# A change to a kernel

A Trainium2 kernel in raw Bass. Each change is traced through the code before it is run; then its result is given, and at the end why.

## The kernel

This version passes the check below. Parts that the changes do not touch are left out, as marked.

~~~python
import math
from contextlib import ExitStack
import numpy as np
import concourse.bass as bass
from concourse import mybir
F32 = mybir.dt.float32
F32R = mybir.dt.float32r
BF16 = mybir.dt.bfloat16
ALU = mybir.AluOpType
ACT = mybir.ActivationFunctionType
X = mybir.AxisListType.X
P = 128
EPS = 1e-5
BANK = 512
ds = bass.ds
def stepper(engine, semaphore, base=0):
    count = [base]
    def step(instruction):
        instruction.then_inc(semaphore, 1)
        count[0] += 1
        engine.wait_ge(semaphore, count[0])
    return step
def wait_first(engine, semaphore, value):
    engine.wait_ge(semaphore, value)
    engine.nop(nofuse=True)
def sbuf(nc, ctx, name, shape, dt=F32):
    return ctx.enter_context(nc.sbuf_tensor(name, shape, dt))
class Core:
    def __init__(self, nc, ctx, dram):
        self.nc, self.ctx, self.dram = nc, ctx, dram
        self.B, self.T, self.C = dram["x"].shape
        self.tiles = self.B * self.T // P
        self.per_batch = self.T // P
        self.x = sbuf(nc, ctx, "residual", [P, self.tiles, self.C])
        self.ident = sbuf(nc, ctx, "identity", [P, P])
        self.minus_half = sbuf(nc, ctx, "minus_half", [P, self.tiles])
        self.arena = sbuf(nc, ctx, "arena", [P, 8 * self.T])
        self.ps = ctx.enter_context(nc.psum_tensor("ps", [P, 8, BANK], F32))
def prefetch(sp, loads):
    for dst, src, arrived in loads:
        sp.dma_start(dst, src).then_inc(arrived, 16)
def semaphore(core, name):
    return core.ctx.enter_context(core.nc.semaphore(name))
class Norm:
    def __init__(self, core, ctx, name, n, groups=1):
        self.core, self.n = core, n
        self.stats = sbuf(core.nc, ctx, name + "_stats", [P, n * groups, 6])
        self.moments = sbuf(core.nc, ctx, name + "_moments", [P, n * groups, 2])
        self.rstd = sbuf(core.nc, ctx, name + "_rstd", [P, n * groups])
        self.counted = semaphore(core, name + "_stats_done")
        self.ready = semaphore(core, name + "_moments_ready")
        self.shifted = semaphore(core, name + "_variance_shifted")
        self.inverse = semaphore(core, name + "_rstd_ready")
def norm_moments(norm, dve, rows, use, group=0):
    for t in range(norm.n):
        ins = dve.bn_stats(norm.stats[:, group * norm.n + t, :], rows(t))
    ins.then_inc(norm.counted, 1)
    wait_first(dve, norm.counted, use + 1)
    for t in range(norm.n):
        ins = dve.bn_aggr(norm.moments[:, group * norm.n + t, :], norm.stats[:, group * norm.n + t, :])
    ins.then_inc(norm.ready, 1)
def norm_rstd(norm, pool, use, group=0):
    columns = slice(group * norm.n, (group + 1) * norm.n)
    wait_first(pool, norm.ready, use + 1)
    pool.tensor_scalar(norm.rstd[:, columns], norm.moments[:, columns, 1], EPS, None, ALU.add).then_inc(norm.shifted, 1)
    pool.wait_ge(norm.shifted, use + 1)
    pool.tensor_tensor(norm.rstd[:, columns], norm.rstd[:, columns], norm.core.minus_half[:, 0:norm.n],
                       ALU.pow).then_inc(norm.inverse, 1)
def norm_wait(norm, dve, use):
    dve.wait_ge(norm.inverse, use + 1)
    dve.wait_ge(norm.ready, use + 1)
def norm_rows(norm, dve, out, rows, t):
    return dve.tensor_scalar(out, rows, norm.moments[:, t, 0:1], norm.rstd[:, t:t + 1], ALU.subtract, ALU.mult)
def norm_tile(norm, engine, out, rows, tile):
    column = lambda v: v.rearrange("p o c -> p (o c)")
    return engine.tensor_scalar(out, column(rows[:, ds(tile, 1), :]), column(norm.moments[:, ds(tile, 1), 0:1]),
                                norm.rstd[:, ds(tile, 1)], ALU.subtract, ALU.mult)
# ... lines 78 to 112 stand in the diff
        with nc.Block() as block:
            @block.sync
            def _(sp):
                rows = d["x"].rearrange("b (t p) c -> p b t c", p=P)
                for b in range(B):
# ... lines 118 to 139 stand in the diff
                def make_u(b):
                    norm_wait(x_norm, dve, b)
# ... lines 142 to 281 stand in the diff
    PAIRS = GROUP * PB
    STEPS = HALVES * PB
    PT = 4
# ... lines 285 to 291 stand in the diff
    jobs_at = [range(cut[k], cut[k + 1]) for k in range(SPLIT)] + [range(0, 1), range(1, 3), range(3, 5), range(5, EARLY)]
    def sequence(u):
        order = []
        for k in range(STEPS):
            if u + (1 if k < SPLIT else 2) < UNITS:
                order += [("max", j) for j in jobs_at[k]]
            if k == SPLIT and u + 1 < UNITS:
                order.append(("shift", 0))
# ... lines 300 to 310 left out
    PER_UNIT = len(sequence(1))
    TURN = {job: taken[1, job] - PER_UNIT for job in sequence(1)}
    def turn_of(u, odd, job):
        if isinstance(u, int):
            return taken[u, job], taken[u, job] % NAT_BUFS
# ... lines 316 to 325 stand in the diff
        mx = sb("maxima", [P, PAIRS])
        neg_rest = sb("neg_max_rest", [PAIRS, P])
# ... lines 328 to 335 stand in the diff
        s_psum, s_free = semaphore(core, "scores_by_key"), semaphore(core, "scores_free")
# ... lines 337 to 344 stand in the diff
                for j in range(1, RING * TURNS + 1):
                    unit(i * (RING * TURNS) + j, i * TURNS + j // RING, j % RING, j % 2)
            for u in range(UNITS - RING, UNITS):
                unit(u, u // RING, u % RING, u % 2)
        def ahead(turn, r, n):
            return turn + (r + n) // RING, (r + n) % RING
        def exists(u):
            return not isinstance(u, int) or u < UNITS
        def starts(u):
# ... lines 354 to 369 stand in the diff
                for side in range(2):
                    row = HALF * side + NAT_ROWS + part
                    sp.dma_start(qst[row:row + 1, r, :, :].rearrange("p h (t q) -> p (h t) q", q=P),
                                 neg_parts[side * PAIRS // 2:(side + 1) * PAIRS // 2, part, :]).then_inc(shift_in[r], 16)
# ... lines 374 to 395 stand in the diff
                    for j in range(1, RING * TURNS + 1):
                        unit(i * (RING * TURNS) + j, i * TURNS + j // RING, j % RING, j % 2)
                for u in range(UNITS - RING, UNITS):
# ... lines 399 to 414 stand in the diff
                    taken_by(turn)
                    p, t, half = j // (2 * PB), j // 2 % PB, j % 2
                    bank = NAT + 2 * buf
                    nc.vector.tensor_reduce(mx_half[:, own, half, :, p * PB + t, :], ps[:, bank:bank + 2, :],
                                            X, ALU.max).then_inc(nat_max, 1)
                def join_halves(own, last):
                    dve.wait_ge(nat_max, last + 1 + NAT0)
                    flat = lambda half: mx_half[:, own, half].rearrange("p x j o -> p (x j o)")
                    nc.vector.tensor_tensor(mx[:], flat(0), flat(1), ALU.max).then_inc(mx_ready, 1)
                def split_maxima(u, sent, turn, buf):
# ... lines 425 to 428 left out
                    nc.vector.tensor_scalar(neg_parts[:, 0, :], m, -1.0, None, ALU.mult).then_inc(shift, 1)
                    dve.wait_ge(shift, u * PARTS + 1)
                    nc.vector.scalar_tensor_tensor(neg_rest[:], m, -1.0, neg_parts[:, 0, :],
                                                   ALU.mult, ALU.subtract).then_inc(nat_max, 1)
                    dve.wait_ge(nat_max, turn + 1 + NAT0)
                    nc.vector.tensor_copy(neg_parts[:, 1, :], neg_rest[:]).then_inc(shift, 1)
                    dve.wait_ge(shift, u * PARTS + 2)
                    nc.vector.tensor_tensor(neg_parts[:, 2, :], neg_rest[:], neg_parts[:, 1, :], ALU.subtract).then_inc(shift, 1)
                def divide_o(u, half, turn, buf):
# ... lines 438 to 440 left out
                    nc.vector.reciprocal(recip[:, half], o[:, :, :, HEAD:HEAD + 1]).then_inc(norm, 1)
                    dve.wait_ge(norm, m + 1)
                    out = o_units[:, ds(u, 1), half * QT:(half + 1) * QT, :].rearrange("p o t (h d) -> p (o t) h d", d=HEAD)
                    nc.vector.tensor_tensor(out, o[:, :, :, 0:HEAD], recip[:, half].to_broadcast([P, QT, GROUP, HEAD]),
                                            ALU.mult).then_inc(nat_max, 1)
                def unit(u, turn, r, odd):
                    nc.vector.tensor_copy(v1[:, r, :, :, 0:HEAD], v_units[:, ds(u, 1), :, :].rearrange(
                        "p o t (h d) -> p (o t) h d", d=HEAD)).then_inc(v_ready, 1)
                    for k in range(STEPS):
# ... lines 450 to 458 left out
                        if k == LAG and not exists(u + 1):
                            dve.wait_ge(fp4_weights.arrived, 16 * len(fp4_weights.loads))
# ... lines 461 to 465 left out
                join_halves(0, turn_of(-1, 0, ("max", PAIRS - 1))[0])
                maximum(1, 0, *turn_of(-1, 0, ("early", 0)))
                split_maxima(0, None, *turn_of(-1, 0, ("shift", 0)))
                for j in range(1, EARLY):
                    maximum(1, j, *turn_of(-1, 0, ("early", j)))
                units(dve, unit)
                divide_o(UNITS - 1, 1, *turn_of(UNITS, 0, ("o", 1)))
# ... lines 473 to 480 stand in the diff
                        act.wait_ge(nat_psum, before + 1)
                    nc.scalar.copy(oT[:], ps[:, PV, :]).then_inc(oT_out, 1)
                def unit(u, turn, r, odd):
                    for k in range(STEPS):
# ... lines 485 to 490 left out
                        for i, h in enumerate(ORDER):
                            act.wait_ge(s_psum, u * STEPS * GROUP + k * GROUP + i + 1)
                            nc.scalar.activation(probs[:, k % PT, h, :], ps[:, (r + k + i) % S_RING, :], ACT.Exp,
                                                 scale=SCALE).then_inc(s_free, 1)
# ... lines 495 to 497 left out
            def _(pe):
                pe.sem_inc(pv, PV0)
                def free_turn(turn):
                    pe.wait_ge(nat_max, turn + 1)
                def scores_by_query(r, j, turn, buf):
                    p, t, half = j // (2 * PB), j // 2 % PB, j % 2
# ... lines 504 to 513 left out
                def products_with_v(u, r, k):
                    half, kb = divmod(k, PB)
# ... lines 516 to 530 left out
                def unit(u, turn, r, odd):
                    pe.wait_ge(shift_in[r], 16 * 2 * PARTS * (turn + 1))
                    for k in range(STEPS):
                        half, kb = divmod(k, PB)
# ... lines 535 to 540 left out
                        for i, h in enumerate(ORDER):
                            pe.wait_ge(s_free, u * STEPS * GROUP + k * GROUP + i + 1)
                            base, p = rows_of(h)
# ... lines 544 to 573 left out
def attention_out_and_router_phase(core, o_units, w, zH, zL, logits, wrT, rb):
    nc, ps, PB, B, T, C = core.nc, core.ps, core.per_batch, core.B, core.T, core.C
    E = wrT.shape[1]
    OT, OUT, ZT, LOGITS = 0, 2, 4, 6
    with ExitStack() as ctx:
        sb = lambda name, shape, dt=F32: sbuf(core.nc, ctx, name, shape, dt)
# ... lines 580 to 593 left out
        with nc.Block() as block:
            @block.gpsimd
            def _(pool):
# ... lines 597 to 600 left out
                def batch(b, more):
                    if more:
                        gather_o(b + 1)
                    norm_rstd(norm, pool, b)
# ... lines 605 to 607 left out
            def _(dve):
# ... lines 609 to 611 left out
                def add(b):
# ... lines 613 to 615 left out
                def batch(b, more):
# ... lines 617 to 626 left out
                    columns = ds(b * T, T)
# ... lines 628 to 635 left out
            def _(act):
# ... lines 637 to 640 left out
                def batch(b, more):
                    if more:
                        copy_oT(b + 1)
                    act.wait_ge(zT_psum, b + 2)
                    act.wait_ge(lg_psum, b + 1)
                    nc.scalar.copy(zb[:], two(ZT)).then_inc(zb_ready, 1)
                    nc.scalar.copy(zH[:, ds(b * T, T)], two(ZT)).then_inc(zH_done, 1)
# ... lines 648 to 650 left out
            def _(pe):
# ... lines 652 to 665 left out
                def batch(b, more):
                    if more:
                        project_o(b + 1)
                    pe.wait_ge(z_ready, b + 1)
                    pe.wait_ge(zL_done, b + 1)
                    for t in range(PB):
                        ins = nc.tensor.transpose(tile(ZT, t), z[:, t, :], core.ident[:])
                    ins.then_inc(zT_psum, 1)
                    pe.wait_ge(zb_ready, b + 1)
                    pe.wait_ge(lg_done, b + 1)
                    for t in range(PB):
                        ins = nc.tensor.matmul(ps[:, LOGITS, t * E:(t + 1) * E], zb[:, t * P:(t + 1) * P], wrT[:],
                                               start=True, stop=True)
                    ins.then_inc(lg_psum, 1)
                project_o(0)
                batches(pe, batch)
def grouped(sources, dst, low=None):
# ... lines 683 to 685 left out
    for i in range(0, len(sources), per_bank):
        some = sources[i:i + per_bank]
        columns = slice(i * n, (i + len(some)) * n)
# ... lines 689 to 691 left out
    nc, ps = core.nc, core.ps
# ... lines 693 to 696 left out
    for n, (sources, dst, low) in enumerate(jobs):
# ... lines 698 to 742 left out
def route_phase(core, weight, logits):
    nc = core.nc
    E = logits.shape[2]
    with ExitStack() as ctx:
        sb = lambda name, shape, dt=F32: sbuf(core.nc, ctx, name, shape, dt)
        N = core.tiles
        prob, left, best = sb("route_prob", [P, N, E]), sb("route_left", [P, N, E]), sb("route_best", [P, N, 1])
# ... lines 750 to 776 left out
class ExpertWeights:
    def __init__(self, core, raw):
        d, C = core.dram, core.C
        E, I, _ = d["L0_ffn_Wg"].shape
# ... lines 781 to 783 left out
        self.arrived = semaphore(core, "experts_loaded")
        self.wg, self.wu, self.wd = rsb("wg", [P, NE, J, C]), rsb("wu", [P, NE, J, C]), rsb("wd", [P, NE, I])
        self.wr, self.rb, self.w_out = rsb("wr", [E, C]), rsb("rb_rows", [P, E]), rsb("w_out", [P, C])
        loads = []
# ... lines 788 to 795 left out
        self.loads = [(dst, src, self.arrived) for dst, src in loads]
def experts_phase(core, raw, fp4, o_units, later):
    nc, d, ps, C = core.nc, core.dram, core.ps, core.C
    E, I, _ = d["L0_ffn_Wg"].shape
    J = I // P
    NE = E + 1
    CHUNK = BANK
    TC = CHUNK // P
    CHUNKS = core.tiles // TC
    with ExitStack() as ctx:
        sb = lambda name, shape, dt=F32: sbuf(core.nc, ctx, name, shape, dt)
# ... lines 807 to 822 left out
        RING = 3
        gate = sb("silu_gate", [P, RING, CHUNK])
        h = sb("hidden_T", [P, RING, J, CHUNK])
        Y = 6
# ... lines 827 to 890 left out
        d, C = core.dram, core.C
        H, DH = d["L1_attn_lambda_q1"].shape
        rsb = lambda name, shape: sbuf(core.nc, raw, name, shape)
        self.arrived = semaphore(core, "diff_loaded")
        size = 2 * H * C
        self.wq, self.wk, self.wv, self.wo = (core.arena[:, n * size:(n + 1) * size].rearrange("p (n c) -> p n c", c=C) for n in range(4))
        self.scale = rsb("rms_scale_cols", [P, 2])
        self.lams = [rsb(f"lambda_{n}", [H, DH]) for n in ("q1", "k1", "q2", "k2")]
        loads = [(w, d["L1_attn_" + n].rearrange("(n p) d -> p n d", p=P))
                 for w, n in ((self.wq, "Wq"), (self.wk, "Wk"), (self.wv, "Wv"))]
# ... lines 901 to 903 left out
        self.loads = [(dst, src, self.arrived) for dst, src in loads]
def differential_weights(core, raw, MH, ML, WH, WL, nlam):
    nc, d, ps, C = core.nc, core.dram, core.ps, core.C
# ... lines 907 to 910 left out
        sb = lambda name, shape, dt=F32: sbuf(core.nc, ctx, name, shape, dt)
        wq, wk, wv, wo, scale, lams = raw.wq, raw.wk, raw.wv, raw.wo, raw.scale, raw.lams
# ... lines 913 to 976 left out
    nc, ps, PB, B, C = core.nc, core.ps, core.per_batch, core.B, core.C
# ... lines 978 to 982 left out
        batch = lambda v, b: v[:, ds(b, 1), :].rearrange("p o t -> p (o t)")
# ... lines 984 to 1021 left out
def differential_phase(core, raw, fp4):
    nc, d, ps, PB, B, T, C = core.nc, core.dram, core.ps, core.per_batch, core.B, core.T, core.C
    H, DH = d["L1_attn_lambda_q1"].shape
    HALVES = T // BANK
    G = BANK // P
    T_BANK, F, UY, O = 4, 5, 6, 7
    with ExitStack() as ctx:
        sb = lambda name, shape, dt=F32: sbuf(core.nc, ctx, name, shape, dt)
# ... lines 1030 to 1044 left out
        I, J = fp4.I, fp4.J
# ... lines 1046 to 1059 left out
        s_psum, max_ready, s_free = semaphore(core, "diff_scores"), semaphore(core, "diff_maxima"), semaphore(core, "diff_scores_free")
# ... lines 1061 to 1092 left out
        batch = lambda v, b: v[:, ds(b, 1), :].rearrange("p o t -> p (o t)")
# ... lines 1094 to 1502 left out
class Fp4Buffers:
    def __init__(self, core, ctx, name, n):
        new = lambda what, shape: sbuf(core.nc, ctx, f"{name}_{what}", shape)
        self.blocks = n // FP4_BLOCK
        self.scale, self.inverse = new("scale", [P, self.blocks, 1]), new("inverse", [P, self.blocks, 1])
        self.scaled, self.magic = new("scaled", [P, n]), new("magic", [P, n])
# ... lines 1509 to 1526 left out
class Fp4Weights:
    def __init__(self, core, raw):
        d, C = core.dram, core.C
        I = d["L1_ffn_w_gate"].shape[0]
        whole = I // P
        self.arrived = semaphore(core, "fp4_w_in")
        self.w = sbuf(core.nc, raw, "fp4_w", [P, 3, -(-I // P) * P])
        self.n = 3 * -(-I // P) * P
        loads = []
        for n, name in enumerate(("w_gate", "w_up")):
            src = d["L1_ffn_" + name]
            loads.append((self.w[:, n, 0:whole * P].rearrange("p (j c) -> p j c", c=C),
                          src[0:whole * P, :].rearrange("(j p) c -> p j c", p=P)))
            loads.append((self.w[0:I - whole * P, n, whole * P:], src[whole * P:, :]))
        loads.append((self.w[:, 2, 0:I], d["L1_ffn_w_down"]))
        self.loads = [(dst, src, self.arrived) for dst, src in loads]
class Fp4Transposed:
    def __init__(self, core, ctx, weights):
        I = core.dram["L1_ffn_w_gate"].shape[0]
        J = -(-I // P)
        self.I, self.J = I, J
        self.wg, self.wu = sbuf(core.nc, ctx, "fp4_wgT", [P, J * P]), sbuf(core.nc, ctx, "fp4_wuT", [P, J * P])
        self.wd = sbuf(core.nc, ctx, "fp4_wdT", [P, J, core.C])
        self.jobs = []
        for n, tr in enumerate((self.wg[:], self.wu[:], self.wd[:].rearrange("p j c -> p (j c)"))):
            self.jobs += grouped([weights.w[:, n, j * P:(j + 1) * P] for j in range(J)], tr)
def fp4_phase(core, weights, first):
    nc, ps, C = core.nc, core.ps, core.C
    wgT, wuT, wdT, I, J = weights.wg, weights.wu, weights.wd, weights.I, weights.J
    PAD = J * P - I
    G = BANK // P
    GROUPS = (core.tiles - first) // G
    with ExitStack() as ctx:
        sb = lambda name, shape, dt=F32: sbuf(core.nc, ctx, name, shape, dt)
# ... lines 1561 to 1568 left out
        Z, GU, HT, Y = 0, 1, 5, 7
# ... lines 1570 to 1574 left out
        tiles = lambda g: slice(first + g * G, first + (g + 1) * G)
        with nc.Block() as block:
            @block.vector
            def _(dve):
# ... lines 1579 to 1603 left out
                def add(g):
# ... lines 1605 to 1647 left out
                def transpose_h(g, t):
                    n = g * G + t
                    if t == 0:
                        pe.wait_ge(hs, (g + 1) * FP4_STEPS)
                    if n >= 2:
                        pe.wait_ge(hT_free, n - 1)
                    for j in range(J):
                        ins = nc.tensor.transpose(ps[:, HT + t % 2, j * P:(j + 1) * P], h4[:, t, j * P:(j + 1) * P], core.ident[:])
                    ins.then_inc(h_psum, 1)
# ... lines 1657 to 1687 left out
def store_phase(core, out):
    nc = core.nc
    stored = semaphore(core, "x_stored")
    with nc.Block() as block:
        @block.sync
        def _(sp):
            sp.dma_start(out.rearrange("b (t p) c -> p (b t) c", p=P), core.x[:]).then_inc(stored, 16)
            sp.wait_ge(stored, 16)
def program(nc, args, out):
    names = {"x": "L0_attn_x", "ln_gamma": "L0_attn_ln_gamma", "ln_beta": "L0_attn_ln_beta", "w_qkv": "L0_attn_w_qkv",
             "b_qkv": "L0_attn_b_qkv", "w_out": "L0_attn_w_out", "b_out": "L0_attn_b_out"}
    dram = {**args, **{short: args[name] for short, name in names.items()}}
    with ExitStack() as ctx:
        core = Core(nc, ctx, dram)
        diff_weights, fp4_weights = DifferentialWeights(core, ctx), Fp4Weights(core, ctx)
        fp4 = Fp4Transposed(core, ctx, fp4_weights)
        units = core.B * 4
        v_units, o_units = (core.arena[:, n * units * core.per_batch * 32:(n + 1) * units * core.per_batch * 32].rearrange(
# ... lines 1706 to 1715 stand in the diff
        store_phase(core, out)
def kernel(**inputs):
    import numpy as np
    import concourse.bacc as bacc
# ... lines 1720 to 1730 left out
~~~

## The check

Each version is built for the chip and then run in the instruction-level simulator with its race detector on. The run must end, and the outputs must be finite and agree with the reference within bounds. A version can fail by a data race, a semaphore race, a deadlock, NaN or inf, wrong values, a read of memory that it has not written, or a refusal by the build. The simulator fills memory that was never written with NaN and refuses most reads of bytes that still belong to an earlier tile.

## Change 1, to the kernel above

~~~diff
--- before.py
+++ after.py
@@ -78,35 +78,63 @@
 HEAD = 8
 GROUP = 4
 PARTS = 3
-def qkv_phase(core, v_units, q_parts_dram, k_parts_dram, padded_weights):
+SCORE_PRODUCTS = ((0, 0), (1, 0), (2, 0), (0, 1), (1, 1), (0, 2))
+STACK_HALF = 64
+class Stacks:
+    RING = 3
+    LOADS = 2 * (PARTS + len(SCORE_PRODUCTS))
+    def __init__(self, core, ctx, q_parts_dram, k_parts_dram):
+        sb = lambda name, shape, dt=F32: sbuf(core.nc, ctx, name, shape, dt)
+        self.k = sb("k_stacks", [P, self.RING, 2, core.T], BF16)
+        self.q = sb("q_stacks", [P, self.RING, 2, core.T], BF16)
+        self.v1 = sb("v_and_one", [P, self.RING, core.per_batch, GROUP, 32])
+        self.u, self.bo = sb("u", [P, core.tiles, core.C]), sb("b_out_rows", [P, core.C])
+        self.q_parts, self.k_parts = q_parts_dram, k_parts_dram
+        self.kd = k_parts_dram.rearrange("h a d t -> (a d) h t")
+        self.qd = q_parts_dram.rearrange("a h d t -> a d h t")
+        self.stored = semaphore(core, "qk_parts_stored")
+        self.loaded = [semaphore(core, f"stack_loaded{r}") for r in range(self.RING)]
+    def load(self, queue, u, r, side):
+        heads = ds(u * GROUP + 2 * side, 2)
+        base = STACK_HALF * side
+        row = base
+        for n in range(PARTS, 0, -1):
+            queue.dma_start(self.k[row:row + n * HEAD, r, :, :], self.kd[0:n * HEAD, heads]).then_inc(self.loaded[r], 16)
+            row += n * HEAD
+        for n, (_, part) in enumerate(SCORE_PRODUCTS):
+            row = base + n * HEAD
+            queue.dma_start(self.q[row:row + HEAD, r, :, :], self.qd[part, :, heads]).then_inc(self.loaded[r], 16)
+def qkv_phase(core, v_units, o_units, stacks, padded_weights):
     nc, d, ps, PB, B = core.nc, core.dram, core.ps, core.per_batch, core.B
     C, T = core.C, core.T
+    ONES = float(np.array([0x3F803F80], np.uint32).view(np.float32)[0])
+    HT, QK, V = 0, 2, 6
     with ExitStack() as ctx:
         sb = lambda name, shape, dt=F32: sbuf(core.nc, ctx, name, shape, dt)
         w = sb("w_qkv", [P, 3 * C])
         gamma, beta = sb("gamma", [P, 1]), sb("beta", [P, 1])
-        bq, bk = sb("b_q", [P, 1]), sb("b_k", [P, 1])
-        bv, bo = sb("b_v_rows", [P, C]), sb("b_out_rows", [P, C])
+        bqk = [sb("b_q", [P, 1]), sb("b_k", [P, 1])]
+        bv, bo = sb("b_v_rows", [P, C]), stacks.bo
         x_norm, u_norm = Norm(core, ctx, "x_norm", PB, B), Norm(core, ctx, "u_norm", PB, B)
-        u, hn = sb("u", [P, core.tiles, C]), sb("hn", [P, PB, C])
-        hT = sb("hT", [P, T])
-        full = [sb("q_full", [P, T]), sb("k_full", [P, T])]
-        rest = [sb("q_rest", [P, T]), sb("k_rest", [P, T])]
-        parts = [sb("q_parts", [P, B, PARTS, T], BF16), sb("k_parts", [P, B, PARTS, T], BF16)]
+        shift = sb("u_norm_shift", [P, B, PB])
+        u, hn = stacks.u, v_units.rearrange("p u t c -> p (u t c)").rearrange("p (b t c) -> p b t c", b=B, c=C)
+        hT = sb("hT", [P, 2, T])
+        full = o_units.rearrange("p u t c -> p (u t c)").rearrange("p (w r t) -> p w r t", w=2, r=2)
+        parts = sb("qk_parts", [P, 2, B, PARTS, T], BF16)
         x_in = [semaphore(core, f"x_in{b}") for b in range(B)]
-        zeroed, ident_made, u_added = semaphore(core, "ident_zeroed"), semaphore(core, "ident_made"), semaphore(core, "u_added")
+        zeroed, ident_made = semaphore(core, "ident_zeroed"), semaphore(core, "ident_made")
         w_in = semaphore(core, "qkv_w_in")
-        k_rounded = semaphore(core, "k_parts_rounded")
+        v1_zeroed, v1_ones, stack_ones = semaphore(core, "v1_zeroed"), semaphore(core, "v1_ones"), semaphore(core, "stack_ones")
         hn_ready, u_ready = semaphore(core, "hn_ready"), semaphore(core, "u_ready")
-        x_plus = semaphore(core, "x_plus_u")
+        shifted = semaphore(core, "u_norm_shift_ready")
         hT_psum, hT_ready = semaphore(core, "hT_psum"), semaphore(core, "hT_ready")
         qk_psum, qk_full, v_psum, v_done = semaphore(core, "qk_psum"), semaphore(core, "qk_full"), semaphore(core, "v_psum"), semaphore(core, "v_done")
-        split = [semaphore(core, "q_split_steps"), semaphore(core, "k_split_steps")]
-        stored = semaphore(core, "qk_parts_stored")
+        first_part, second_part = semaphore(core, "qk_first_part"), semaphore(core, "qk_second_part")
+        rest_made, third_part = semaphore(core, "qk_rest_made"), semaphore(core, "qk_third_part")
         weights = [(w[:], d["w_qkv"]), (gamma[:], d["ln_gamma"].rearrange("(c a) -> c a", a=1)),
                    (beta[:], d["ln_beta"].rearrange("(c a) -> c a", a=1)),
-                   (bq[:], d["b_qkv"][0:C].rearrange("(c a) -> c a", a=1)),
-                   (bk[:], d["b_qkv"][C:2 * C].rearrange("(c a) -> c a", a=1)),
+                   (bqk[0][:], d["b_qkv"][0:C].rearrange("(c a) -> c a", a=1)),
+                   (bqk[1][:], d["b_qkv"][C:2 * C].rearrange("(c a) -> c a", a=1)),
                    (bv[:], d["b_qkv"][2 * C:3 * C].partition_broadcast(P)),
                    (bo[:], d["b_out"].partition_broadcast(P))]
         arrived = 16 * len(weights)
@@ -118,22 +146,21 @@
                     sp.dma_start(core.x[:, b * PB:(b + 1) * PB, :], rows[:, b]).then_inc(x_in[b], 16)
                 for dst, src in weights:
                     sp.dma_start(dst, src).then_inc(w_in, 16)
-                with sp.Fori(0, B) as b:
-                    for which, dst in ((0, q_parts_dram), (1, k_parts_dram)):
-                        if which == 0:
-                            sp.wait_ge(split[0], b * 4 + 5)
-                        else:
-                            sp.wait_ge(split[1], b * 2 + 3)
+                for b in range(B):
+                    heads = slice(b * (C // HEAD), (b + 1) * (C // HEAD))
+                    for which, dst in ((0, stacks.q_parts), (1, stacks.k_parts)):
+                        sp.wait_ge(third_part, 2 * b + which + 1)
                         for part in range(PARTS):
-                            src = parts[which][:, ds(b, 1), part, :].rearrange("p b t -> p (b t)")
-                            heads = ds(b * (C // HEAD), C // HEAD)
                             out = dst[part, heads] if which == 0 else dst[heads, part]
-                            sp.dma_start(out, src).then_inc(stored, 16)
-                sp.wait_ge(stored, 16 * 2 * PARTS * B)
+                            sp.dma_start(out, parts[:, which, b, part, :]).then_inc(stacks.stored, 16)
+                    if b == 0:
+                        sp.wait_ge(stacks.stored, 16 * 2 * PARTS)
+                        sp.wait_ge(stack_ones, 2 * stacks.RING)
+                        for r in range(stacks.RING):
+                            for side in range(2):
+                                stacks.load(sp, r, r, side)
             @block.vector
             def _(dve):
-                dve.sem_inc(split[0], 1)
-                dve.sem_inc(v_done, 1)
                 def x_moments(b):
                     dve.wait_ge(x_in[b], 16)
                     norm_moments(x_norm, dve, lambda t: core.x[:, b * PB + t, :], b, b)
@@ -142,140 +169,155 @@
                     for t in range(b * PB, (b + 1) * PB):
                         ins = norm_rows(x_norm, dve, u[:, t, :], core.x[:, t, :], t)
                     ins.then_inc(u_ready, 1)
-                def make_hn(b):
-                    norm_wait(u_norm, dve, b)
-                    dve.wait_ge(hT_psum, b + 1)
-                    for t in range(PB):
-                        ins = norm_tile(u_norm, dve, hn[:, t, :], u, b * PB + t)
-                    ins.then_inc(hn_ready, 1)
+                def u_moments(b):
+                    wait_first(dve, u_ready, b + 1)
+                    norm_moments(u_norm, dve, lambda t: u[:, b * PB + t, :], b, b)
+                def take_rest(b):
+                    for which in range(2):
+                        dve.wait_ge(first_part, 2 * b + which + 1)
+                        nc.vector.tensor_tensor(full[:, which, b % 2, :], full[:, which, b % 2, :], parts[:, which, b, 0, :],
+                                                ALU.subtract).then_inc(rest_made, 1)
+                def take_third(b):
+                    for which in range(2):
+                        dve.wait_ge(second_part, 2 * b + which + 1)
+                        nc.vector.tensor_tensor(parts[:, which, b, 2, :], full[:, which, b % 2, :], parts[:, which, b, 1, :],
+                                                ALU.subtract).then_inc(third_part, 1)
+                def take_v(b):
+                    dve.wait_ge(v_psum, b + 1)
+                    v_rows = v_units[:, b * GROUP:(b + 1) * GROUP, :, :].rearrange("p g t c -> p t g c")
+                    nc.vector.tensor_tensor(v_rows, ps[:, V:V + 2, :].rearrange("p k (t g c) -> p (k t) g c", g=GROUP, c=32),
+                                            bv[:].rearrange("p (o g c) -> p o g c", o=1, g=GROUP).to_broadcast([P, PB, GROUP, 32]),
+                                            ALU.add).then_inc(v_done, 1)
                 x_moments(0)
                 x_moments(1)
+                make_u(0)
+                u_moments(0)
+                x_moments(2)
+                make_u(1)
+                u_moments(1)
+                x_moments(3)
+                make_u(2)
+                u_moments(2)
+                take_rest(0)
+                make_u(3)
+                u_moments(3)
+                dve.wait_ge(w_in, arrived)
                 for b in range(B):
-                    make_u(b)
-                    if b + 2 < B:
-                        x_moments(b + 2)
-                    wait_first(dve, u_ready, b + 1)
-                    norm_moments(u_norm, dve, lambda t: u[:, b * PB + t, :], b, b)
-                    if b == 1:
-                        make_hn(0)
-                def batch(b, more):
-                    if more:
-                        make_hn(b + 1)
-                    dve.wait_ge(qk_full, 2 * b + 2)
-                    step = stepper(dve, split[0], b * 4 + 1)
-                    src, left, out = full[0], rest[0], parts[0]
-                    part = lambda n: out[:, ds(b, 1), n, :].rearrange("p b t -> p (b t)")
-                    step(nc.vector.tensor_copy(part(0), src[:]))
-                    step(nc.vector.tensor_tensor(left[:], src[:], part(0), ALU.subtract))
-                    step(nc.vector.tensor_copy(part(1), left[:]))
-                    nc.vector.tensor_tensor(part(2), left[:], part(1), ALU.subtract).then_inc(split[0], 1)
-                    dve.wait_ge(v_psum, b + 2)
-                    v_rows = v_units[:, ds(b * GROUP, GROUP), :, :].rearrange("p g t c -> p t g c")
-                    nc.vector.tensor_tensor(v_rows, ps[:, 6:8, :].rearrange("p k (t g c) -> p (k t) g c", g=GROUP, c=32),
-                                            bv[:].rearrange("p (o g c) -> p o g c", o=1, g=GROUP).to_broadcast([P, PB, GROUP, 32]),
-                                            ALU.add).then_inc(v_done, 1)
-                dve.wait_ge(w_in, arrived)
-                with dve.Fori(0, B - 1) as b:
-                    batch(b, True)
-                batch(B - 1, False)
+                    if b + 1 < B:
+                        take_rest(b + 1)
+                    take_third(b)
+                    take_v(b)
             @block.gpsimd
             def _(pool):
-                pool.sem_inc(split[1], 1)
                 pool.memset(core.minus_half[:], -0.5).then_inc(zeroed, 1)
                 pool.memset(core.ident[:], 0.0).then_inc(zeroed, 1)
-                pool.memset(padded_weights[:], 0.0)
                 pool.wait_ge(zeroed, 2)
                 pool.affine_select(out=core.ident[:], in_=core.ident[:], compare_op=ALU.not_equal, fill=1.0,
                                    base=0, pattern=[[-1, P]], channel_multiplier=1).then_inc(ident_made, 1)
+                pool.memset(padded_weights[:], 0.0)
+                pool.memset(stacks.v1[:], 0.0).then_inc(v1_zeroed, 1)
+                def u_rstd(b):
+                    norm_rstd(u_norm, pool, b, b)
+                    pool.wait_ge(u_norm.inverse, b + 1)
+                    columns = slice(b * PB, (b + 1) * PB)
+                    pool.tensor_tensor(shift[:, b, :], u_norm.moments[:, columns, 0], u_norm.rstd[:, columns],
+                                       ALU.mult).then_inc(shifted, 1)
+                    pool.wait_ge(shifted, 2 * b + 1)
+                    pool.tensor_scalar(shift[:, b, :], shift[:, b, :], -1.0, None, ALU.mult).then_inc(shifted, 1)
                 norm_rstd(x_norm, pool, 0, 0)
                 norm_rstd(x_norm, pool, 1, 1)
                 for b in range(B):
+                    u_rstd(b)
                     if b + 2 < B:
                         norm_rstd(x_norm, pool, b + 2, b + 2)
-                    norm_rstd(u_norm, pool, b, b)
-                pool.wait_ge(u_ready, B)
-                pool.tensor_tensor(core.x[:], core.x[:], u[:], ALU.add).then_inc(u_added, 1)
-                pool.wait_ge(w_in, arrived)
-                pool.wait_ge(u_added, 1)
-                pool.nop(nofuse=True)
-                pool.tensor_tensor(core.x[:], core.x[:], bo[:].rearrange("p (o c) -> p o c", o=1).to_broadcast([P, core.tiles, C]),
-                                   ALU.add).then_inc(x_plus, 1)
-                with pool.Fori(0, B) as b:
-                    out = parts[1]
-                    part = lambda n: out[:, ds(b, 1), n, :].rearrange("p b t -> p (b t)")
-                    wait_first(pool, k_rounded, b * 2 + 1)
-                    pool.tensor_tensor(rest[1][:], full[1][:], part(0), ALU.subtract).then_inc(split[1], 1)
-                    wait_first(pool, k_rounded, b * 2 + 2)
-                    pool.tensor_tensor(part(2), rest[1][:], part(1), ALU.subtract).then_inc(split[1], 1)
+                    if b == 0:
+                        pool.wait_ge(v1_zeroed, 1)
+                        pool.memset(stacks.v1[:, :, :, :, HEAD:HEAD + 1], 1.0).then_inc(v1_ones, 1)
+                        pool.wait_ge(v1_ones, 1)
+                        for r in range(stacks.RING):
+                            for side in range(2):
+                                row = STACK_HALF * side + 32
+                                pool.memset(stacks.k[row:row + 32, r].bitcast(F32), ONES).then_inc(stack_ones, 1)
+                                pool.wait_ge(stack_ones, 2 * r + side + 1)
             @block.scalar
             def _(act):
-                act.sem_inc(qk_full, 1)
+                def make_hn(b):
+                    act.wait_ge(u_norm.inverse, b + 1)
+                    act.wait_ge(shifted, 2 * b + 2)
+                    for t in range(PB):
+                        ins = nc.scalar.activation(hn[:, b, t, :], u[:, b * PB + t, :], ACT.Identity,
+                                                   bias=shift[:, b, t:t + 1], scale=u_norm.rstd[:, b * PB + t:b * PB + t + 1])
+                    ins.then_inc(hn_ready, 1)
+                def take_hT(b):
+                    act.wait_ge(hT_psum, b + 1)
+                    if b >= 2:
+                        act.wait_ge(v_psum, b - 1)
+                    nc.scalar.activation(hT[:, b % 2, :], ps[:, HT:HT + 2, :].rearrange("p k n -> p (k n)"), ACT.Identity,
+                                         bias=beta[:], scale=gamma[:]).then_inc(hT_ready, 1)
+                def take_full(b):
+                    for which in range(2):
+                        act.wait_ge(qk_psum, 2 * b + which + 1)
+                        if b >= 2:
+                            act.wait_ge(third_part, 2 * (b - 2) + which + 1)
+                        bank = QK + 2 * which
+                        nc.scalar.activation(full[:, which, b % 2, :], ps[:, bank:bank + 2, :].rearrange("p k n -> p (k n)"),
+                                             ACT.Identity, bias=bqk[which][:]).then_inc(qk_full, 1)
+                    for which in range(2):
+                        act.wait_ge(qk_full, 2 * b + which + 1)
+                        nc.scalar.activation(parts[:, which, b, 0, :], full[:, which, b % 2, :], ACT.Identity).then_inc(first_part, 1)
+                def take_second(b):
+                    for which in range(2):
+                        act.wait_ge(rest_made, 2 * b + which + 1)
+                        nc.scalar.activation(parts[:, which, b, 1, :], full[:, which, b % 2, :], ACT.Identity).then_inc(second_part, 1)
+                make_hn(0)
                 act.wait_ge(w_in, arrived)
-                def take_hT(b):
-                    act.wait_ge(hT_psum, b + 2)
-                    act.wait_ge(v_psum, b + 1)
-                    nc.scalar.activation(hT[:], ps[:, 0:2, :].rearrange("p k n -> p (k n)"), ACT.Identity,
-                                         bias=beta[:], scale=gamma[:]).then_inc(hT_ready, 1)
-                def batch(b, more):
-                    for which, bias in ((0, bq), (1, bk)):
-                        act.wait_ge(qk_psum, 2 * b + which + 1)
-                        act.wait_ge(split[which], b * (4 if which == 0 else 2) + 1)
-                        nc.scalar.activation(full[which][:], ps[:, 2 + 2 * which:4 + 2 * which, :].rearrange("p k n -> p (k n)"),
-                                             ACT.Identity, bias=bias[:]).then_inc(qk_full, 1)
-                    part = lambda n: parts[1][:, ds(b, 1), n, :].rearrange("p b t -> p (b t)")
-                    act.wait_ge(qk_full, 2 * b + 3)
-                    nc.scalar.activation(part(0), full[1][:], ACT.Identity).then_inc(k_rounded, 1)
-                    if more:
+                take_hT(0)
+                make_hn(1)
+                for b in range(B):
+                    take_full(b)
+                    if b + 1 < B:
                         take_hT(b + 1)
-                    act.wait_ge(split[1], b * 2 + 2)
-                    nc.scalar.activation(part(1), rest[1][:], ACT.Identity).then_inc(k_rounded, 1)
-                take_hT(0)
-                with act.Fori(0, B - 1) as b:
-                    batch(b, True)
-                batch(B - 1, False)
+                    if b + 2 < B:
+                        make_hn(b + 2)
+                    take_second(b)
             @block.tensor
             def _(pe):
-                pe.sem_inc(hT_psum, 1)
-                pe.sem_inc(hT_ready, 1)
-                pe.sem_inc(v_psum, 1)
                 pe.wait_ge(ident_made, 1)
                 def transpose_h(b):
                     pe.wait_ge(hn_ready, b + 1)
+                    if b:
+                        pe.wait_ge(hT_ready, b)
+                    for t in range(PB):
+                        ins = nc.tensor.transpose(ps[:, HT + t // 4, (t % 4) * P:(t % 4 + 1) * P],
+                                                  hn[:, b, t, :], core.ident[:])
+                    ins.then_inc(hT_psum, 1)
+                transpose_h(0)
+                pe.wait_ge(w_in, arrived)
+                for b in range(B):
                     pe.wait_ge(hT_ready, b + 1)
+                    for which in range(2):
+                        if b:
+                            pe.wait_ge(qk_full, 2 * (b - 1) + which + 1)
+                        for half in range(T // BANK):
+                            ins = nc.tensor.matmul(ps[:, QK + 2 * which + half, :], w[:, which * C:(which + 1) * C],
+                                                   hT[:, b % 2, half * BANK:(half + 1) * BANK], start=True, stop=True)
+                        ins.then_inc(qk_psum, 1)
+                    if b + 1 < B:
+                        transpose_h(b + 1)
+                    if b:
+                        pe.wait_ge(v_done, b)
                     for t in range(PB):
-                        ins = nc.tensor.transpose(ps[:, t // 4, (t % 4) * P:(t % 4 + 1) * P],
-                                                  hn[:, t, :], core.ident[:])
-                    ins.then_inc(hT_psum, 1)
-                pe.wait_ge(w_in, arrived)
-                def batch(b, more):
-                    pe.wait_ge(hT_ready, b + 2)
-                    for which in range(2):
-                        pe.wait_ge(qk_full, 2 * b + 1)
-                        for half in range(T // BANK):
-                            ins = nc.tensor.matmul(ps[:, 2 + 2 * which + half, :], w[:, which * C:(which + 1) * C],
-                                                   hT[:, half * BANK:(half + 1) * BANK], start=True, stop=True)
-                        ins.then_inc(qk_psum, 1)
-                    if more:
-                        transpose_h(b + 1)
-                    pe.wait_ge(v_done, b + 1)
-                    for t in range(PB):
-                        ins = nc.tensor.matmul(ps[:, 6 + t // 4, (t % 4) * P:(t % 4 + 1) * P], hT[:, t * P:(t + 1) * P],
+                        ins = nc.tensor.matmul(ps[:, V + t // 4, (t % 4) * P:(t % 4 + 1) * P], hT[:, b % 2, t * P:(t + 1) * P],
                                                w[:, 2 * C:3 * C], start=True, stop=True)
                     ins.then_inc(v_psum, 1)
-                transpose_h(0)
-                with pe.Fori(0, B - 1) as b:
-                    batch(b, True)
-                batch(B - 1, False)
-def attention_phase(core, v_units, o_units, q_parts_dram, k_parts_dram, fp4_weights, later):
+def attention_phase(core, v_units, o_units, stacks, fp4_weights, later):
     nc, ps, PB, T = core.nc, core.ps, core.per_batch, core.T
     UNITS = core.B * 4
-    RING = 3
+    RING = stacks.RING
     TURNS = 2
-    HALF = 64
-    PRODUCTS = ((0, 0), (1, 0), (2, 0), (0, 1), (1, 1), (0, 2))
-    NAT_ROWS = HEAD * len(PRODUCTS)
+    HALF = STACK_HALF
+    NAT_ROWS = HEAD * len(SCORE_PRODUCTS)
     ROWS = NAT_ROWS + PARTS
-    ONES = float(np.array([0x3F803F80], np.uint32).view(np.float32)[0])
     SCALE = 1.0 / math.sqrt(HEAD)
     HALVES = T // BANK
     QT = BANK // P
@@ -285,7 +327,7 @@
     S_RING, NAT, NAT_BUFS, PV = 3, 3, 2, 7
     ORDER = (0, 2, 1, 3)
     LAG = 2
-    LOADS = 2 * (PARTS + len(PRODUCTS))
+    LOADS = stacks.LOADS
     EARLY = 7
     SPLIT = STEPS - 4
     cut = [EARLY + (PAIRS - EARLY) * k // SPLIT for k in range(SPLIT + 1)]
@@ -316,10 +358,8 @@
         return u * PER_UNIT + TURN[job], (odd * PER_UNIT + TURN[job]) % NAT_BUFS
     with ExitStack() as ctx:
         sb = lambda name, shape, dt=F32: sbuf(core.nc, ctx, name, shape, dt)
-        kst = sb("k_stacks", [P, RING, 2, T], BF16)
-        qst = sb("q_stacks", [P, RING, 2, T], BF16)
+        kst, qst, v1, loaded = stacks.k, stacks.q, stacks.v1, stacks.loaded
         probs = sb("probs", [P, PT, GROUP, BANK])
-        v1 = sb("v_and_one", [P, RING, PB, GROUP, 32])
         oT = sb("oT", [P, BANK])
         recip = sb("recip", [P, HALVES, QT, GROUP, 1])
         mx_half = sb("maxima_of_halves", [P, 2, HALVES, 2, PAIRS // 2, 1])
@@ -328,8 +368,7 @@
         neg_parts = sb("neg_max_parts", [PAIRS, PARTS, P], BF16)
         fp4_rounder = Fp4Buffers(core, ctx, "fp4_weights", fp4_weights.n)
         fp4_rounded = semaphore(core, "fp4_weights_rounded")
-        ones_set, v1_set = semaphore(core, "ones_set"), semaphore(core, "v1_set")
-        loaded = [semaphore(core, f"stack_loaded{r}") for r in range(RING)]
+        u_added = semaphore(core, "x_plus_u")
         shift_in = [semaphore(core, f"shift_loaded{r}") for r in range(RING)]
         nat_psum, nat_max = semaphore(core, "scores_by_query"), semaphore(core, "nat_free")
         mx_ready, shift = semaphore(core, "maxima_ready"), semaphore(core, "shift_steps")
@@ -337,8 +376,6 @@
         pv, oT_out = semaphore(core, "probs_free"), semaphore(core, "oT_copied")
         norm, v_ready = semaphore(core, "o_norm_steps"), semaphore(core, "v_unit_ready")
         S0, NAT0, PV0 = S_RING, NAT_BUFS, PT
-        kd = k_parts_dram.rearrange("h a d t -> (a d) h t")
-        qd = q_parts_dram.rearrange("a h d t -> a d h t")
         def units(engine, unit):
             unit(0, 0, 0, 0)
             with engine.Fori(0, (UNITS - 1 - RING) // (RING * TURNS)) as i:
@@ -354,16 +391,6 @@
             return isinstance(u, int) and u == 0
         def rows_of(h):
             return HALF * (h // 2), h % 2
-        def load_stacks(queue, u, r, side):
-            heads = ds(u * GROUP + 2 * side, 2)
-            base = HALF * side
-            row = base
-            for n in range(PARTS, 0, -1):
-                queue.dma_start(kst[row:row + n * HEAD, r, :, :], kd[0:n * HEAD, heads]).then_inc(loaded[r], 16)
-                row += n * HEAD
-            for n, (_, part) in enumerate(PRODUCTS):
-                row = base + n * HEAD
-                queue.dma_start(qst[row:row + HEAD, r, :, :], qd[part, :, heads]).then_inc(loaded[r], 16)
         def send_shift(sp, u, r):
             sp.wait_ge(shift, (u + 1) * PARTS)
             for part in range(PARTS):
@@ -374,22 +401,15 @@
         with nc.Block() as block:
             @block.sync
             def _(sp):
-                sp.wait_ge(ones_set, 2)
-                load_stacks(sp, 0, 0, 0)
-                sp.wait_ge(ones_set, 4)
-                load_stacks(sp, 1, 1, 0)
-                load_stacks(sp, 1, 1, 1)
                 send_shift(sp, 0, 0)
-                sp.wait_ge(ones_set, 6)
-                load_stacks(sp, 2, 2, 0)
-                load_stacks(sp, 2, 2, 1)
                 send_shift(sp, 1, 1)
+                sp.wait_ge(stacks.stored, 16 * 2 * PARTS * core.B)
                 prefetch(sp, later)
                 def unit(u, turn, r, odd):
-                    if exists(u + 2):
+                    if exists(u + 2) and not starts(u):
                         sp.wait_ge(s_psum, u * STEPS * GROUP)
                         for side in range(2):
-                            load_stacks(sp, u + 2, (r + 2) % RING, side)
+                            stacks.load(sp, u + 2, (r + 2) % RING, side)
                     if exists(u + 1):
                         send_shift(sp, u + 1, (r + 1) % RING)
                 with sp.Fori(0, (UNITS - 1 - RING) // (RING * TURNS)) as i:
@@ -399,16 +419,13 @@
                     unit(u, u // RING, u % RING, u % 2)
             @block.gpsimd
             def _(pool):
-                for r in range(RING):
-                    for side in range(2):
-                        pool.memset(kst[HALF * side + 32:HALF * side + 64, r].bitcast(F32), ONES).then_inc(ones_set, 1)
+                pool.tensor_tensor(core.x[:], core.x[:], stacks.u[:], ALU.add).then_inc(u_added, 1)
+                pool.wait_ge(u_added, 1)
+                pool.tensor_tensor(core.x[:], core.x[:], stacks.bo[:].rearrange("p (o c) -> p o c", o=1).to_broadcast(
+                    [P, core.tiles, core.C]), ALU.add)
             @block.vector
             def _(dve):
-                dve.memset(v1[:], 0.0).then_inc(v1_set, 1)
                 dve.sem_inc(nat_max, NAT0)
-                dve.wait_ge(v1_set, 1)
-                for r in range(RING):
-                    nc.vector.memset(v1[:, r, :, :, HEAD:HEAD + 1], 1.0)
                 def taken_by(turn):
                     dve.wait_ge(nat_psum, turn + 1)
                 def maximum(own, j, turn, buf):
@@ -473,8 +490,6 @@
             @block.scalar
             def _(act):
                 act.sem_inc(s_free, S0)
-                act.wait_ge(ones_set, 2)
-                load_stacks(act, 0, 0, 1)
                 def take_o(u, half, before):
                     act.wait_ge(pv, u * STEPS + (half + 1) * PB + PV0)
                     if before is not None:
@@ -1706,10 +1721,12 @@
             "p (u t c) -> p u t c", t=core.per_batch, c=32) for n in range(2))
         q_parts = nc.dram_tensor("q_parts_dram", [PARTS, units * GROUP, HEAD, core.T], BF16, kind="Internal").ap()
         k_parts = nc.dram_tensor("k_parts_dram", [units * GROUP, PARTS, HEAD, core.T], BF16, kind="Internal").ap()
-        qkv_phase(core, v_units, q_parts, k_parts, fp4_weights.w)
         with ExitStack() as raw:
             expert_weights = ExpertWeights(core, raw)
-            attention_phase(core, v_units, o_units, q_parts, k_parts, fp4_weights, fp4_weights.loads + expert_weights.loads)
+            with ExitStack() as attention:
+                stacks = Stacks(core, attention, q_parts, k_parts)
+                qkv_phase(core, v_units, o_units, stacks, fp4_weights.w)
+                attention_phase(core, v_units, o_units, stacks, fp4_weights, fp4_weights.loads + expert_weights.loads)
             experts_phase(core, expert_weights, fp4, o_units, diff_weights.loads)
         differential_phase(core, diff_weights, fp4)
         fp4_phase(core, fp4, core.tiles - core.per_batch)
~~~

### Trace

1. Hunks in order.
- A new `Stacks` owns `k`, `q`, `v1`, `u`, `bo`, `stored`, `loaded[r]` and `load`.
- `qkv_phase` puts `hn` in `v_units`, `full` in `o_units`, doubles `hT`, merges `parts` into `[P, 2, B, 3, T]`, and gets new semaphores.
- SP: unrolled stores, then loads of units 0 to 2 after batch 0. The final wait on `stored` is removed.
- DVE, Pool, ACT and PE: reordered; Pool sets `v1` and the ones rows; ACT makes `hn`.
- `attention_phase`: stack setup removed, `stored` waited later on SP, Pool adds `u` and `bo` to `core.x`.
- `program`: `Stacks` spans both phases and expert weights are allocated first.

2. Sizes. `make_u(3)` and two V banks give B=4, T=1024, PB=8, C=128, 16 units, 32 tiles. `v_units` and `o_units` have 4096 fp32 columns each. `hn[:, b]` is columns 1024b to 1024b+1023, and `v_units[:, 4b:4b+4]` is the same range (4·256). `full` is 2·2·1024 = 4096. Both views fit.

3. Does `take_v(b)` overwrite `hn[b]` before its transposes? It waits `v_psum` b+1. PE increments that after `hT_ready` b+1, which ACT raises after `hT_psum` b+1, the end of those transposes. Closed.

4. Norm chain. `make_hn(b)` on ACT reads `u`, `shift` and `rstd`. `shifted` reaches 2b+2 only after Pool has used `u_norm.ready` b+1. DVE raises that after `wait_first(dve, u_ready, b + 1)`. Pool's in-place negation waits `shifted` 2b+1. Writers precede readers.

5. Deadlock, first trips. DVE issues u_moments(0), (1), (2), then `take_rest(0)`, needing `first_part` 1 and 2. ACT reaches `take_full(0)` after `make_hn(1)`, needing `u_norm.inverse` 2; u_moments(1) precedes it on DVE. PE gives `qk_psum` 1, 2 after `hT_ready` 1. `make_u(3)` needs `x_norm.inverse` 4, which Pool gives at b=1. No cycle.

6. Deadlock, middle and last. ACT at b=2 needs `third_part` 1, 2, from `take_third(0)`; that follows `take_rest(1)`, whose `first_part` 3, 4 came from `take_full(1)`. At b=3 it needs `third_part` 3, 4, from `take_third(1)` after `take_rest(2)`, fed by `take_full(2)`. `take_hT(3)` needs `v_psum` 2, and PE then needs `v_done` 1. DVE's b=3 waits for `second_part` 8 and `v_psum` 4. All counts are reachable.

7. Slots and banks. `full[which, b%2]` is rewritten after `third_part` 2(b-2)+which+1, hence after both readers. `hT[b%2]` is rewritten after `v_psum` b-1, the V product of b-2. Banks 0-1 are guarded by `hT_ready` b, banks 2-5 by `qk_full` 2(b-1)+which+1, banks 6-7 by `v_done` b. The Trainium skill forbids two engines in one bank and quadrant at once; these waits prevent it.

8. Stacks. Ones rows 32-63 and 96-127 are set, `stack_ones` reaches 6, then SP loads rows 0-47 of each half. `v1` ones wait `v1_zeroed`. Each load side issues 3+6 = 9 DMAs, so 18 per slot equals `LOADS`. The wait at b=0 is 16·2·3 = 96, and only six stores have then been issued, so the count cannot be filled by others. Units 0 to 2 lie in batch 0's 16 heads.

9. Later loads. SP waits `stored` for 16·6·4 = 384 before `unit(1)` loads unit 3. DRAM ordering is closed. `not starts(u)` changes nothing on SP, which never calls unit 0.

10. Operands: Pool touches only SBUF; ACT takes bias and scale as [P, 1] columns; the `v1` memset has the rank the old whole memset had. Pool's final `core.x` add has no increment, and its consumers are in later blocks. The old `x_plus` also had no printed waiter.

11. Space: the qkv part is 49792 (core) + 53760 (stacks) + 49152 (parts) + 8192 (hT) + about 4.5 KB, near 165 KB. Expert and fp4 sizes depend on unprinted dimensions, so the total cannot be formed.

12. The removed wait is `sp.wait_ge(stored, 16 * 2 * PARTS * B)` at the end of qkv. What else did it guard? The stores read `parts`, which lives in `qkv_phase`'s own ExitStack. After return those bytes are free, yet batches 1 to 3 have 18 stores that nothing in qkv waits for. The last six start only after `third_part` 7 and 8, just before DVE's closing `take_v(3)`.

13. Who takes these bytes? Assuming freed space is reused in order, qkv's region is about 4.5 KB of `w`, rows and norms, 8 KB of `hT`, then `parts` from about 12.7 KB to 61.9 KB. Attention allocates `probs` (4·4·512·4 = 32768), `oT` (2048), `recip` and `mx_half` (512 at about 34.9 KB). `probs` lies on `parts` of which=0, b=0 to 3; `mx_half` lies near offset 22.2 KB, in the b=3, which=0 slice (18432 to 24576). Keeping both 49152 and the new buffers apart would need well over 200 KB before fp4 and experts, so reuse is forced.

14. Does anything order those writes after the stores? DVE writes `mx_half` after `nat_psum`, from PE scores on stacks loaded on `loaded[0]`, whose DMAs were issued before the b=1 stores. ACT writes `probs` after `s_psum`. The only wait for 384 is on SP, after `send_shift(sp, 1, 1)`, which itself needs `shift` 6, produced during unit 0. So `mx_half` and `probs` are written before that wait passes, and it holds back no compute engine.

15. Could the block's end or the queue close it? The Trainium skill says only a DMA's full semaphore count shows completion, and placing DMAs on one queue does not order their completion. An engine barrier is not a completion of these SP DMAs; the printed code waits on semaphores for DMAs, as `store_phase` does. No printed line makes the block's end wait for DMAs, though its builder code is unseen. Six 256 KB stores also take several microseconds, so real overlap with the first maxima is plausible.

16. Weighing: control flow, banks and counts hold. The one open fault is SBUF reuse: stores of `parts` still reading while attention writes `mx_half` and `probs` over them. The forecast is a data race at the start of attention, with doubt only over what the block's end waits for and the exact placement.

Verdict before the run: it fails with a data race (chance of passing: 36 in 100).

### Result

The version failed with a data race.

~~~text
RaceCondition: Single-core race (core 0)
WRITE(maxima_of_halves) without proper synchronization with prior op READ(qk_parts) that updates qk_parts_stored to 320, but this WRITE only waited on qk_parts_stored >= 96. The prior op is SDMA packets on HWDGE queue of SP (qSPDynamicHW) engines 0,1,2,3,4,5,6,7,8,9,10,11,12,13,14,15 (#84 on engine 0).
Prior Instruction I-145 :  SP DMACopy out=[dt.bfloat16@q_parts_dram_set+917504:[[1024, 128], [1, 1024]]] in=[dt.bfloat16@qk_parts_set+10240:[[24576, 128], [1, 1024]]] queue=qSPDynamicHW mode=Copy oob_is_err=True cce_op=AluOpType.bypass single_packet=False ant_dge_precooked=True  update:S[qk_parts_stored]+=16
Current Instruction I-1203 : DVE TensorReduce wait:S[scores_by_query]>=1 out=[dt.float32@maxima_of_halves_set:[[128, 128], [16, 2]]] in=[dt.float32@ps_set+1536:[[4096, 128], [512, 2], [1, 512]]] op=AluOpType.max axis=AxisListType.X  update:S[nat_free]++1
~~~

## Trying a fix

Steps 12 to 14 found this. I-145, reaching 320, is store 20: batch 3, which=0, part=1 (10240 = 3·3072 + 1024). I-1203 writes `maxima_of_halves`; its only inherited count is batch 0's 96. SP must wait for all 384 before qkv's block ends.

~~~diff
--- before.py
+++ after.py
@@ -160,4 +160,5 @@
                             for side in range(2):
                                 stacks.load(sp, r, r, side)
+                sp.wait_ge(stacks.stored, 16 * 2 * PARTS * B)
             @block.vector
             def _(dve):
~~~

All 24 stores are issued before the new wait, so 384 is reachable and only the full count passes it. The block's end then orders every attention write after the reads of `qk_parts`, as in the passing kernel. The early loads of units 0 to 2 stay, the later SP wait becomes redundant, and no space is added. The remaining risk is a second fault in attention or later that this race hid. Chance of passing: 84 in 100.

The patched version passed the check.

The pass confirms that waiting for all 24 stores before qkv's block ends removes the reported race; the patched version was not run on a chip. It cures the fault and keeps the early stack loads, but gives up the overlap of the last stores with attention. "SP must wait" there is too strong: DVE and ACT waiting for the full count before their first writes to reused bytes would likely do, untested.

## Why change 1 failed

The deciding rule comes from the Trainium skill's DMA page: only the full semaphore count shows that a DMA has finished. Before the change, SP's last line in `qkv_phase` applied it to every store, so no source buffer was freed while a store still read it. A chip lacks the order too once that line is gone, so stored q parts could be corrupted; not run.

The trace in hindsight. Steps 12 to 14 decided it; step 13's placement is confirmed for `mx_half`. Step 13 is false in one count: "well over 200 KB before fp4 and experts". The core, stacks, qkv and printed attention buffers sum to 165392 + 36864 = 202256 bytes, under the 208 KiB usable, so its "reuse is forced" needed the unprinted fp4 and expert sizes. Step 14's "it holds back no compute engine" is too wide: SP sends unit 2's shift only after that wait, and PE waits for it on `shift_in`; for the unit 0 writes the clause holds. Step 15's doubt is settled: the block's end alone did not order these stores before the write, and with SP's wait in front of it, it does. The `probs` overlap is likely but not named by the message; the patched version orders it through the same wait.

To carry over. When a phase's final DMA wait is removed or moved later, check which freed source buffers those DMAs still read, and whether every first writer of the reused bytes is ordered after those reads.
